# A change to a kernel

A Trainium2 kernel in raw Bass. Each change is traced through the code before it is run; then its result is given, and at the end why.

## The inputs

From the reference program:

~~~python
kernel_name = 'mk_decoder_postln_d1_seqx_r4_ed4d60'
~~~

The reference program's inputs, by name, type and shape:

~~~text
x: float32 [4, 512, 256]
ctx_1024: float32 [4, 512, 256]
L0_attn_Wq: float32 [256, 256]
L0_attn_Wk: float32 [256, 256]
L0_attn_Wv: float32 [256, 256]
L0_attn_Wo: float32 [256, 256]
L0_attn_gamma: float32 [16]
L0_ffn_weight: float32 [256, 256]
L0_ffn_bias: float32 [256]
~~~

## The kernel

This version passes the check below. Parts that the changes do not touch are left out, as marked.

~~~python
import concourse.bass as bass
from concourse import mybir
from contextlib import ExitStack
F32, F32R, BF16, I16 = mybir.dt.float32, mybir.dt.float32r, mybir.dt.bfloat16, mybir.dt.int16
ALU = mybir.AluOpType
ACT = mybir.ActivationFunctionType
AX = mybir.AxisListType
B, S, E, H = 4, 512, 256, 16
D = E // H
P = 128
T = S // P
C = E // P
HC = H // C
SCALE = D ** -0.5
EPS = 1e-5
FP8_MAX = 448.0
BLOCKS = 3
TOP_AT = (slice(0, 2), slice(0, 3, 2))
REST_AT = (slice(2, 3), slice(1, 2))
NORM = BLOCKS * D
ROWS = NORM + 4
HALF = P // 2
QUAD = HC // 2
WAYS = 2
SCORES = 3 * H // WAYS
SLOTS = 8
GROUP = 4
PACK = 1280
KEY_AT = {3: 0, 2: 512, 0: 896, 1: 1024}
CTX_AT = {0: 0, 1: 512, 3: 896, 2: 1024}
def past(n):
    return n + 1
def column(n):
    return 2 * (n % 2) + n % GROUP // 2
def stacked(n):
    g = n // GROUP
    return QUAD * (g // 2) + 2 * (n % GROUP // 2) + g % 2
def head(n):
    g = n // GROUP
    return HC * (g // 2) + 2 * column(n) + g % 2
def decoder_layer(nc, x, ctx_in, Wq, Wk, Wv, Wo, gamma, weight, bias, out):
    es = ExitStack()
    with es:
        def sb(name, shape, dt=F32):
            return es.enter_context(nc.sbuf_tensor(name, shape, dt))
        def ps(name, shape):
            return es.enter_context(nc.psum_tensor(name, shape, F32))
        def sem(name):
            return es.enter_context(nc.semaphore(name))
# ... lines 50 to 52 left out
        piece_dram = nc.dram_tensor("piece_dram", [B * 2 * C, BLOCKS, P, S], F32).ap()
        norm_dram = nc.dram_tensor("norm_dram", [B, 2, H, 2, S], F32).ap()
        w_low = {n: sb(n + "_low", [P, C, E], F32R) for n in ("wq", "wk", "wv")}
        wo_sb = sb("wo_sb", [P, C, E])
        ident = sb("ident", [P, P])
        gamma_bc = sb("gamma_bc", [P, H])
        head_of = sb("head_of", [P, HC])
        norm_w = sb("norm_w", [P, C, 32])
        q_scale = sb("q_scale", [P, C])
        clamp_lo = sb("clamp_lo", [P, H])
        clamp_hi = sb("clamp_hi", [P, H])
        neg_half = sb("neg_half", [P, T])
        bias_bc = sb("bias_bc", [P, E])
        c_in = sb("c_in", [P, T, E])
        xT_high = sb("xT_high", [P, C, S], F32R)
        xT_low = sb("xT_low", [P, C, S], F32R)
        w_high = {n: sb(n + "_high", [P, C, E], F32R) for n in ("wq", "wk", "wv")}
        cT = sb("cT", [P, C, S])
        piece = sb("piece", [P, 4, 2, S], F32R)
        square = sb("square", [P, 4, S])
        n_piece = sb("n_piece", [P, 2, S], F32R)
        q_stack = sb("q_stack", [P, H // 2, S], F32R)
        k_stack = sb("k_stack", [P, H // 2, S], F32R)
        v_sb = sb("v_sb", [P, T, H, 2 * D])
        e_sb = sb("e_sb", [P, SLOTS, PACK])
        gram = sb("gram", [P, PACK])
        oT = sb("oT", [P, C, S])
        y = sb("y", [P, T, E])
        x1 = sb("x1", [P, T, E])
# ... lines 82 to 92 left out
        x2b = sb("x2b", [P, B * T, E])
# ... lines 94 to 99 left out
        s_ps = [ps(f"s_ps{i}", [P, 2 * S]) for i in range(WAYS)]
        z_ps = ps("z_ps", [P, S])
        o_ps = ps("o_ps", [P, S])
        m_ps = [ps(f"m_ps{i}", [P, S]) for i in range(2)]
# ... lines 104 to 147 left out
        gram_act = sem("gram_act")
        v_act = sem("v_act")
        x2T_act = sem("x2T_act")
        scaled = sem("scaled")
        x_parts = sem("x_parts")
        w_tops = sem("w_tops")
        w_parts = sem("w_parts")
        rest_dve = sem("rest_dve")
        norm_rest = sem("norm_rest")
        clamped = sem("clamped")
        cT_dve = sem("cT_dve")
        added = sem("added")
        seen = sem("seen")
        normed = sem("normed")
        x2T_dve = sem("x2T_dve")
        step = sem("step")
        amax_dve = sem("amax_dve")
        scale_dve = sem("scale_dve")
        wT_dve = sem("wT_dve")
# ... lines 167 to 170 left out
        row_means = sem("row_means")
        masked = sem("masked")
        gram_masked = sem("gram_masked")
        var_ready = sem("var_ready")
# ... lines 175 to 193 left out
        def by_head(w):
            return w.rearrange("p k (c h d) -> p (k c) h d", c=C, d=D)
        def by_depth(w):
            return w.rearrange("p k (c d h) -> p (k c) h d", c=C, d=D)
        block = es.enter_context(nc.Block())
        @block.sync
        def _(sp):
            sp.dma_start(x2b[:, 0:T, :], x_rows[:, 0:T, :]).then_inc(x_in_ld[0], 16)
            sp.dma_start(gamma_bc[:], gamma.rearrange("(a h) -> a h", a=1).to_broadcast([P, H])).then_inc(gamma_in, 16)
            for s in (oT_act, x2T_act, x2T_dve, wo_mm, xat_mm, biased, added):
                sp.sem_inc(s, past(0))
            sp.dma_start(wn, weight.rearrange("(c p) n -> p c n", p=P)).then_inc(ffn_in, 16)
            sp.dma_start(bias_bc[:], bias.rearrange("(a h) -> a h", a=1).to_broadcast([P, E])).then_inc(ffn_in, 16)
            sp.dma_start(c_in[:], ctx_rows[:, 0:T, :]).then_inc(c_in_ld, 16)
            def cell_of(pb, u):
                return bass.ds(4 * pb + 2 * (u % 2) + u // 2, 1)
            def top_out(pb, u):
                sp.wait_ge(piece1, 4 * pb + u + 1)
                sp.dma_start(piece_dram[cell_of(pb, u)].rearrange("a i p s -> p (a i) s")[:, TOP_AT[u % 2], :],
                             piece[:, u, 0:1, :].bitcast(F32).to_broadcast([P, 2, S])).then_inc(piece_st[u], 16)
            def rest_out(pb, u):
                sp.wait_ge(rest_dve, 4 * pb + u + 1)
                sp.dma_start(piece_dram[cell_of(pb, u)].rearrange("a i p s -> p (a i) s")[:, REST_AT[u % 2], :],
                             piece[:, u, 1:2, :].bitcast(F32)).then_inc(piece_st[u], 16)
            def load(pb, u, first, heads=slice(0, QUAD), landed=None):
                c = u // 2
                if u == 0:
# ... lines 221 to 231 left out
            def norms_out(pb, c):
                sp.wait_ge(norm1, pb + 1)
                sp.wait_ge(norm_rest, pb + 1)
                for w in range(2):
                    at = 64 * c + 32 * w
                    sp.dma_start(norm_dram[bass.ds(pb, 1), w, c * HC:(c + 1) * HC].rearrange("a h i s -> (a h) i s"),
                                 n_piece[at:at + HC].bitcast(F32)).then_inc(norm_st, 16)
            def norms_back(pb, c, stored=64):
                sp.wait_ge(norm_st, 64 * pb + stored)
                src = norm_dram[bass.ds(pb, 1)].rearrange("a w (c z h) i s -> w c z i (a h) s", c=C, z=2)
                for w, stack in enumerate((k_stack, q_stack)):
                    for z in range(2):
                        at = HALF * z + NORM + 2 * (1 - w)
                        sp.dma_start(stack[at:at + 2, c * QUAD:(c + 1) * QUAD, :].bitcast(F32), src[w, c, z]).then_inc(norm_ld[c], 16)
            def rows_in(b):
                sp.dma_start(x2b[:, T * b:T * b + T, :], x_rows[:, T * b:T * b + T, :]).then_inc(x_in_ld[b], 16)
            def context_in(n):
                sp.wait_ge(cT_mm, 2 * n)
                sp.dma_start(c_in[:], ctx_rows[:, bass.ds(T * n, T), :]).then_inc(c_in_ld, 16)
# ... lines 251 to 290 left out
            for n in range(B * T // 2):
                sp.wait_ge(normed, 8 * B + 2 * (n + 1))
                sp.dma_start(out_rows[:, 2 * n:2 * n + 2, :], x2b[:, 2 * n:2 * n + 2, :]).then_inc(out_st, 16)
            sp.wait_ge(out_st, 16 * (B * T // 2))
        @block.tensor
        def _(pe):
            mm, tr = nc.tensor.matmul, nc.tensor.transpose
            def x_transposed(pb, c, close):
                pe.wait_ge(x_in_ld[pb], 16)
                if close:
                    pe.wait_ge(added, past(4 * (pb - 2) + c + 1))
                elif pb == 1:
                    pe.wait_ge(v_act, c + 1)
                for t in range(T):
                    last = tr(m_ps[c][:, t * P:(t + 1) * P], x2b[:, T * pb + t, c * P:(c + 1) * P], ident[:])
                last.then_inc(xT_mm, 1)
            def project(pb, u, bank, alone=False):
                side, c = u % 2, u // 2
                if u == 0:
                    pe.wait_ge(x_parts, 2 * pb + 2)
                elif c == 1 and not alone:
                    pe.wait_ge(squared, 4 * pb + u)
                    pe.wait_ge(rest_dve, 4 * pb + u)
                name = ("wk", "wq")[side]
                n = 0
                for k in range(C):
                    for w, a in ((w_high[name], xT_high), (w_high[name], xT_low), (w_low[name], xT_high)):
                        last = mm(bank[:, 0:S], w[:, k, c * P:(c + 1) * P], a[:, k, :],
                                  start=(n == 0), stop=(n == 3 * C - 1))
                        n += 1
                last.then_inc(proj_mm, 1)
            def norms(pb):
                pe.wait_ge(squared, 4 * pb + 4)
                pe.wait_ge(rest_dve, 4 * pb + 4)
                for c in range(C):
                    for side in range(2):
                        at = 64 * c + 32 * side
                        last = mm(m_ps[1][at:at + 32, :], norm_w[:, c, :], square[:, 2 * c + side, :], start=True, stop=True)
                last.then_inc(norm_mm, 1)
            def norms_first(c):
                pe.wait_ge(squared, 2 * c + 2)
                for side in range(2):
                    at = 64 * c + 32 * side
                    last = mm(o_ps[at:at + 32, :], norm_w[:, c, :], square[:, 2 * c + side, :], start=True, stop=True)
                last.then_inc((norm_first, norm_mm)[c], 1)
            def values(pb, n, first=False):
                if not first:
                    pe.wait_ge(gram_act, 3 * pb)
                    pe.wait_ge((rest_dve, norm_rest)[n], (4 * pb + 1, pb + 1)[n])
                    pe.wait_ge((x2T_act, x2T_dve)[n], past(pb - 1))
                for t in (2 * n, 2 * n + 1):
                    i = 0
                    for k in range(C):
                        for a, w in ((xT_high, w_high["wv"]), (xT_high, w_low["wv"]), (xT_low, w_high["wv"])):
                            last = mm(m_ps[n][:, (t % 2) * E:(t % 2 + 1) * E], a[:, k, t * P:(t + 1) * P],
                                      w[:, k, :], start=(i == 0), stop=(i == 3 * C - 1))
                            i += 1
                last.then_inc(v_mm, 1)
            def ctx_transposed(n, c, prep, first=False):
                pe.wait_ge(c_in_ld, 16 * (n + 1))
                if first and c == 0:
                    pe.wait_ge(squared, 5)
                    pe.wait_ge(rest_dve, 5)
                elif first:
                    pe.wait_ge(norm_rest, 2)
                elif c == 0:
                    pe.wait_ge(added, past(4 * n))
                elif prep:
                    pe.wait_ge(norm_rest, n + 2)
                else:
                    pe.wait_ge(added, past(4 * n - 2))
                for t in range(T):
                    last = tr(m_ps[c][:, t * P:(t + 1) * P], c_in[:, t, c * P:(c + 1) * P], ident[:])
                last.then_inc(cT_mm, 1)
            def context_gram(n, i):
# ... lines 366 to 368 left out
                if i == 2:
                    pe.wait_ge(gram_act, 3 * n + 1)
                for j in ((0,), (1, 3), (2,))[i]:
                    w, at = S - P * j, CTX_AT[j] - i * S
                    for k in range(C):
                        last = mm(m_ps[i % 2][:, at:at + w], cT[:, k, j * P:(j + 1) * P],
                                  cT[:, k, j * P:S], start=(k == 0), stop=(k == C - 1))
                last.then_inc(gram_mm, 1)
            def product(dst, p, h, j):
                w, n = P * (j + 1), stacked(2 * p + h)
                rows = slice(HALF * h, HALF * h + ROWS)
                return mm(dst, k_stack[rows, n, j * P:(j + 1) * P], q_stack[rows, n, 0:w], start=True, stop=True)
            def distances(b, p, first=False):
                if p in (0, HC // 2):
                    c = p // (HC // 2)
                    pe.wait_ge(norm_ld[c], 64 * (b + 1))
                    pe.wait_ge(*((stack_first, 64) if first and p == 0 else (stack_ld[c], 64 * (b + 1))))
                elif first and p == 1:
                    pe.wait_ge(stack_ld[0], 64)
                if not (first and p == 0):
                    pe.wait_ge(exp_done, SCORES * b + 3 * p)
                product(z_ps[:, 2 * P:4 * P], p, 1, 1).then_inc(z_half, 1)
                for h in range(2):
                    product(s_ps[0][:, h * S:(h + 1) * S], p, h, 3).then_inc(a_mm, 1)
                for h in range(2):
                    product(s_ps[1][:, h * S:h * S + 3 * P], p, h, 2)
                for h in range(2):
                    product(s_ps[1][:, h * S + 3 * P:(h + 1) * S], p, h, 0).then_inc(b_mm, 1)
                pe.wait_ge(z_half, HC * b + p + 1)
                product(z_ps[:, 0:2 * P], p, 0, 1).then_inc(z_mm, 1)
            def attend(b, g, js=(3, 2, 1, 0)):
                if js[0] == 3:
                    pe.wait_ge(masked, H * b + GROUP * (g + 1))
                    if g == 0:
                        pe.wait_ge(v_act, 2 * b + 2)
                        pe.wait_ge(oT_act, past(2 * b))
                    if g == 2:
                        pe.wait_ge(oT_act, past(2 * b + 1))
                for j in js:
                    w = P * (j + 1)
                    for n in range(GROUP * g, GROUP * g + GROUP):
                        slot, q = n % SLOTS, column(n)
                        last = mm(o_ps[32 * q:32 * q + 32, 0:w], v_sb[:, j, head(n), :], e_sb[:, slot, KEY_AT[j]:KEY_AT[j] + w],
                                  start=(g % 2 == 0 and j == 3), stop=(g % 2 == 1 and j == 0))
                if js[-1] == 0:
                    last.then_inc(exp_free, 1)
            def project_out(b, p, scores):
                if scores:
                    pe.wait_ge(v_act, 2 * b + 3 + p)
                else:
                    pe.wait_ge((x2T_act, x2T_dve)[p], past(b))
                pe.wait_ge(oT_act, past(2 * b + 2))
                for t in (2 * p, 2 * p + 1):
                    for c in range(C):
                        last = mm(m_ps[p][:, (t % 2) * E:(t % 2 + 1) * E], oT[:, c, t * P:(t + 1) * P],
                                  wo_sb[:, c, :], start=(c == 0), stop=(c == C - 1))
                last.then_inc(wo_mm, 1)
            def attend_context(b, p, prep=False, rows=None):
                if p == 0:
                    pe.wait_ge(gram_masked, b + 1)
                if p == 1:
                    pe.wait_ge(added, past(4 * b + 3))
                elif prep:
                    pe.wait_ge(squared, 4 * b + 9)
                    pe.wait_ge(rest_dve, 4 * b + 9)
                for t in rows or (2 * p, 2 * p + 1):
                    pe.wait_ge(normed, 8 * b + t + 1)
                    for j in range(t + 1):
                        at = CTX_AT[j] + P * (t - j)
                        last = mm(m_ps[0][:, (t % 2) * E:(t % 2 + 1) * E], gram[:, at:at + P], x1[:, j, :],
                                  start=(j == 0), stop=(j == t))
                if t % 2:
                    last.then_inc(xat_mm, 1)
            def x2_transposed(b, c, scores):
                if scores:
                    pe.wait_ge(gram_act, 3 * b + 6 - c)
                pe.wait_ge(normed, 8 * b + 8)
                for t in range(T):
                    last = tr(m_ps[c][:, t * P:(t + 1) * P], x2[:, t, c * P:(c + 1) * P], ident[:])
                last.then_inc(x2T_mm, 1)
            def period(n, scores, prep):
                if scores:
                    distances(n, 0)
                attend(n - 1, 3)
                if scores:
                    values(n, 0)
                    distances(n, 1)
                    values(n, 1)
                project_out(n - 1, 0, scores)
                if scores:
                    distances(n, 2)
                project_out(n - 1, 1, scores)
                if prep:
                    x_transposed(n + 1, 0, True)
                    x_transposed(n + 1, 1, True)
                if scores:
                    distances(n, 3)
                    attend(n, 0)
                if prep:
                    project(n + 1, 0, m_ps[0])
                if scores:
                    distances(n, 4)
                if prep:
                    project(n + 1, 1, m_ps[1])
                attend_context(n - 1, 0, prep)
                if scores:
                    distances(n, 5)
                    attend(n, 1)
                if prep:
                    project(n + 1, 2, m_ps[1])
                if scores:
                    distances(n, 6)
                attend_context(n - 1, 1, False, (2,))
                if prep:
                    project(n + 1, 3, m_ps[1])
                attend_context(n - 1, 1, False, (3,))
                if scores:
                    distances(n, 7)
                if prep:
                    norms(n + 1)
                if scores:
                    ctx_transposed(n, 0, prep)
                    attend(n, 2, (3, 2))
                    ctx_transposed(n, 1, prep)
                    attend(n, 2, (1, 0))
                    context_gram(n, 0)
                    context_gram(n, 1)
                    context_gram(n, 2)
                x2_transposed(n - 1, 0, scores)
                x2_transposed(n - 1, 1, scores)
            def warmed(times):
                for _ in range(times):
                    tr(o_ps[:, 0:P], ident[:], ident[:])
# ... lines 502 to 556 left out
            pe.wait_ge(ones_row_set, 1)
            tr(banks[5][0:1, 0:P], fin[:, 0:1], ident[:]).then_inc(amax_row, 1)
            pe.wait_ge(amax_top, 1)
            mm(banks[4][:, 0:1], ones_row, top, start=True, stop=True).then_inc(amax_spread, 1)
            pe.wait_ge(ident_scaled, 1)
            for n in range(B * T // 2):
# ... lines 563 to 579 left out
        def _(act):
            act_fn = nc.scalar.activation
            def x_transposed(pb, c):
                act.wait_ge(xT_mm, 2 * pb + c + 1)
                act.wait_ge(v_mm, 2 * pb)
                act_fn(xT_high[:, c, :], m_ps[c][:], ACT.Copy).then_inc(xT_act, 1)
            act.dma_start(w_raw["wk"], Wk.rearrange("(c p) n -> p c n", p=P)).then_inc(wk_in, 16)
            act.dma_start(w_raw["wq"], Wq.rearrange("(c p) n -> p c n", p=P)).then_inc(wq_in, 16)
            act.dma_start(w_raw["wv"], Wv.rearrange("(c p) n -> p c n", p=P)).then_inc(wv_in, 16)
            act.dma_start(wo_sb[:], Wo.rearrange("(c p) n -> p c n", p=P)).then_inc(wo_in, 16)
            def w_top(name, loaded):
                act.wait_ge(loaded, 16)
                dst, src = (by_depth(w_high[name]), by_head(w_raw[name])) if name != "wv" else (w_high[name][:], w_raw[name])
                act_fn(dst, src, ACT.Copy).then_inc(w_tops, 1)
            def piece_1(pb, u, bank):
                act.wait_ge(proj_mm, 4 * pb + u + 1)
                act.wait_ge(piece_st[u], 32 * pb)
                if u % 2 == 1:
                    act_fn(piece[:, u, 0, :], bank[:, 0:S], ACT.Copy, scale=q_scale[:, u // 2:u // 2 + 1]).then_inc(piece1, 1)
                else:
                    act_fn(piece[:, u, 0, :], bank[:, 0:S], ACT.Copy).then_inc(piece1, 1)
            def square_of(pb, u, bank):
                act.wait_ge(norm_mm, pb)
                act_fn(square[:, u, :], bank[:, 0:S], ACT.Square).then_inc(squared, 1)
            def pieces(pb, u, bank):
                piece_1(pb, u, bank)
                square_of(pb, u, bank)
            def norm_1(pb):
                act.wait_ge(norm_mm, pb + 1)
                act.wait_ge(norm_st, 64 * pb)
                act_fn(n_piece[:, 0, :], m_ps[1][:], ACT.Copy).then_inc(norm1, 1)
            def norm_1_first(c):
                act.wait_ge((norm_first, norm_mm)[c], 1)
                rows = slice(HALF * c, HALF * c + HALF)
                act_fn(n_piece[rows, 0, :], o_ps[rows, :], ACT.Copy).then_inc((norm1_first, norm1)[c], 1)
            def exps(b, p, parts=(0, 1, 2)):
                slot = 2 * p % SLOTS
                for i in parts:
                    if i == 0 and p % 2 == 0:
                        act.wait_ge(exp_free, 4 * b + p // 2 + 1)
                    if i < 2:
                        act.wait_ge((a_mm, b_mm)[i], H * b + 2 * p + 2)
                        act_fn(e_sb[:, slot:slot + 2, i * S:(i + 1) * S], s_ps[i][:].rearrange("p (h s) -> p h s", h=2),
                               ACT.Exp).then_inc(exp_done, 1)
                    else:
                        act.wait_ge(z_mm, HC * b + p + 1)
                        act_fn(e_sb[:, slot:slot + 2, 2 * S:PACK], z_ps[:].rearrange("p (h s) -> p h s", h=2),
                               ACT.Exp).then_inc(exp_done, 1)
            def heads_out(b, c):
                act.wait_ge(exp_free, 4 * b + 2 * c + 4)
                act.wait_ge(wo_mm, past(2 * b))
                act_fn(oT[:, c, :], o_ps[:], ACT.Copy).then_inc(oT_act, 1)
            def ctx_transposed(pb):
                act.wait_ge(cT_mm, 2 * pb + 1)
                act.wait_ge(gram_mm, 3 * pb)
                act_fn(cT[:, 0, :], m_ps[0][:], ACT.Copy).then_inc(cT_act, 1)
            def context_gram(pb, n):
                if n == 0:
                    act.wait_ge(xat_mm, past(2 * pb))
                act.wait_ge(gram_mm, 3 * pb + n + 1)
                a, z = n * S, min(n * S + S, PACK)
                act_fn(gram[:, a:z], m_ps[n % 2][:, 0:z - a], ACT.Copy).then_inc(gram_act, 1)
            def values(pb, n):
                act.wait_ge(exp_free, 4 * pb + 2)
                act.wait_ge(v_mm, 2 * pb + n + 1)
                for t in range(2):
                    dst = v_sb[:, 2 * n + t].rearrange("p (a r) (z d) -> p a r z d", r=2, z=2)
                    s = m_ps[n][:, t * E:(t + 1) * E].rearrange("p (a r d) -> p a r d", r=2, d=D)
                    for r in range(2):
                        last = act_fn(dst[:, :, r, r, :], s[:, :, r, :], ACT.Copy)
                last.then_inc(v_act, 1)
            def x2_transposed(b):
                act.wait_ge(x2T_mm, 2 * b + 1)
                act_fn(x2T[:, 0, bass.ds(S * b, S)], m_ps[0][:], ACT.Copy).then_inc(x2T_act, 1)
            def period(n, scores, prep):
                if scores:
                    exps(n, 0)
                heads_out(n - 1, 1)
                if scores:
                    values(n, 0)
                    exps(n, 1)
                    values(n, 1)
                    exps(n, 2)
                if prep:
                    x_transposed(n + 1, 0)
                    x_transposed(n + 1, 1)
                if scores:
                    exps(n, 3)
                if prep:
                    pieces(n + 1, 0, m_ps[0])
                if scores:
                    exps(n, 4)
                if prep:
                    pieces(n + 1, 1, m_ps[1])
                if scores:
                    exps(n, 5)
                    heads_out(n, 0)
                if prep:
                    pieces(n + 1, 2, m_ps[1])
                if scores:
                    exps(n, 6)
                if prep:
                    pieces(n + 1, 3, m_ps[1])
                if scores:
                    exps(n, 7, (0,))
                if prep:
                    norm_1(n + 1)
                if scores:
                    exps(n, 7, (1, 2))
                    ctx_transposed(n)
                    context_gram(n, 0)
                    context_gram(n, 1)
                    context_gram(n, 2)
                x2_transposed(n - 1)
# ... lines 694 to 740 left out
            def near(b):
                act_fn(x2_near[:, b], x2T[:, :, b * S:(b + 1) * S], ACT.Copy, scale=fin[:, 2:3]).then_inc(scaled, 1)
            near(0)
            near(1)
# ... lines 745 to 747 left out
            for n in range(B * T // 2):
                act.wait_ge(shift_ready, n + 1)
                for t in range(2):
                    at = 2 * n + t
                    act_fn(x2b[:, at, :], banks[n][:, t * E:(t + 1) * E], ACT.Identity, bias=shift[:, at:at + 1],
                           scale=row_rstd[:, at:at + 1]).then_inc(normed, 1)
        @block.vector
        def _(dve):
            done = [0]
            def link(ins):
                done[0] += 1
                ins.then_inc(step, 1)
                dve.wait_ge(step, done[0])
            def x_split(pb, c):
                dve.wait_ge(xT_act, 2 * pb + c + 1)
                nc.vector.tensor_tensor(xT_low[:, c, :], m_ps[c][:], xT_high[:, c, :].bitcast(F32), ALU.subtract).then_inc(x_parts, 1)
            def w_rest(name, n):
                dve.wait_ge(w_tops, n)
                if name == "wv":
                    nc.vector.tensor_tensor(w_low[name][:], w_raw[name], w_high[name][:].bitcast(F32), ALU.subtract).then_inc(w_parts, 1)
                else:
                    nc.vector.tensor_tensor(by_depth(w_low[name]), by_head(w_raw[name]), by_depth(w_high[name].bitcast(F32)),
                                            ALU.subtract).then_inc(w_parts, 1)
            def rests(pb, u, bank):
                dve.wait_ge(piece1, 4 * pb + u + 1)
                scale = q_scale[:, u // 2:u // 2 + 1] if u % 2 == 1 else 1.0
                dve.wait_ge(squared, 4 * pb + u + 1)
                nc.vector.scalar_tensor_tensor(piece[:, u, 1, :], bank[:, 0:S], scale, piece[:, u, 0, :].bitcast(F32),
                                               ALU.mult, ALU.subtract).then_inc(rest_dve, 1)
            def norm_rests(pb):
                dve.wait_ge(norm1, pb + 1)
                nc.vector.tensor_tensor(n_piece[:, 1, :], m_ps[1][:], n_piece[:, 0, :].bitcast(F32), ALU.subtract).then_inc(norm_rest, 1)
            def norm_rests_first(c):
                dve.wait_ge((norm1_first, norm1)[c], 1)
                rows = slice(HALF * c, HALF * c + HALF)
                nc.vector.tensor_tensor(n_piece[rows, 1, :], o_ps[rows, :], n_piece[rows, 0, :].bitcast(F32),
                                        ALU.subtract).then_inc((norm_rest_first, norm_rest)[c], 1)
            def clamp(b, h):
                dve.wait_ge(exp_done, SCORES * b + 3 * (h // 2) + 3)
                e = e_sb[:, h % SLOTS, :]
                nc.vector.tensor_scalar(e, e, clamp_hi[:, head(h):head(h) + 1], clamp_lo[:, head(h):head(h) + 1],
                                        ALU.min, ALU.max).then_inc(clamped, 1)
            def ctx_transposed(pb):
                dve.wait_ge(cT_mm, 2 * pb + 2)
                dve.wait_ge(gram_mm, 3 * pb)
                nc.vector.tensor_copy(cT[:, 1, :], m_ps[1][:]).then_inc(cT_dve, 1)
            def ln_add(b, n, p):
                dve.wait_ge((wo_mm, xat_mm)[n], past(2 * b + p + 1))
                res = x1[:, 2 * p:2 * p + 2, :] if n else x2b[:, bass.ds(T * b + 2 * p, 2), :]
                rows = y[:, 2 * p:2 * p + 2, :]
                nc.vector.tensor_tensor(rows, m_ps[p * (1 - n)][:].rearrange("p (t e) -> p t e", e=E),
                                        res, ALU.add).then_inc(added, 1)
            def ln_stats(p, rows):
                for t in range(2):
                    last = nc.vector.bn_stats(stats[:, 2 * p + t, :], rows[:, t, :])
                last.then_inc(seen, 1)
            def ln_aggr(p):
                for t in range(2):
                    last = nc.vector.bn_aggr(mean_var[:, 2 * p + t, :], stats[:, 2 * p + t, :])
                last.then_inc(seen, 1)
            def ln_var(p):
                nc.vector.tensor_scalar(var_eps[:, 2 * p:2 * p + 2], mean_var[:, 2 * p:2 * p + 2, 1], EPS, None,
                                        ALU.add).then_inc(var_ready, 1)
            def ln_sums(b, n, p):
                k = 4 * b + 2 * n
# ... lines 813 to 835 left out
            def x2_transposed(b):
                dve.wait_ge(x2T_mm, 2 * b + 2)
                nc.vector.tensor_copy(x2T[:, 1, bass.ds(S * b, S)], m_ps[1][:]).then_inc(x2T_dve, 1)
            def largest(b):
                dve.wait_ge(normed, 8 * b + 8)
                nc.vector.tensor_reduce(amax[:, bass.ds(b, 1)], x2[:], AX.XY, ALU.max,
                                        apply_absolute_value=True).then_inc(amax_dve, 1)
            def period(n, scores, prep):
                if scores:
                    clamp(n, 0)
                    clamp(n, 1)
                    clamp(n, 2)
                ln_sums(n - 1, 0, 0)
                if scores:
                    clamp(n, 3)
                ln_sums(n - 1, 0, 1)
                if prep:
                    x_split(n + 1, 0)
                    x_split(n + 1, 1)
                if scores:
                    clamp(n, 4)
                ln_out(n - 1, 0, 0)
                ln_out(n - 1, 0, 1)
                if scores:
                    clamp(n, 5)
                if prep:
                    rests(n + 1, 0, m_ps[0])
                if scores:
                    clamp(n, 6)
                    clamp(n, 7)
                ln_sums(n - 1, 1, 0)
                if prep:
                    rests(n + 1, 1, m_ps[1])
                if scores:
                    clamp(n, 8)
                    clamp(n, 9)
                    clamp(n, 10)
                    clamp(n, 11)
                if prep:
                    rests(n + 1, 2, m_ps[1])
                if scores:
                    clamp(n, 12)
                    clamp(n, 13)
                if prep:
                    rests(n + 1, 3, m_ps[1])
                ln_sums(n - 1, 1, 1)
                if prep:
                    norm_rests(n + 1)
                if scores:
                    clamp(n, 14)
                    clamp(n, 15)
                    ctx_transposed(n)
                ln_out(n - 1, 1, 0)
                ln_out(n - 1, 1, 1)
                largest(n - 1)
                if scores:
                    x2_transposed(n - 1)
            def quantise(src, scale, near, tmp, t):
                link(nc.vector.tensor_scalar(tmp.bitcast(I16), near.bitcast(I16), 0x7F80, None, ALU.bitwise_and))
                link(nc.vector.tensor_scalar(tmp, tmp, 2.0 ** -6, 1.5 * 2.0 ** 20, ALU.max, ALU.mult))
                for c in range(C):
                    last = nc.vector.scalar_tensor_tensor(t[:, c], src[:, c], scale, tmp[:, c], ALU.mult, ALU.add)
                return last
            nc.vector.memset(q_stack[:].bitcast(F32), 1.0).then_inc(ones_set, 1)
            dve.wait_ge(const_pool, 1)
            link(nc.vector.tensor_reduce(head_of[:, 0:HC], ident[:].rearrange("p (d h) -> p h d", h=HC), AX.X, ALU.add))
            link(nc.vector.memset(norm_w[:], 0.0))
            def norm_weights():
                dve.wait_ge(gamma_in, 16)
                for c in range(C):
                    link(nc.vector.scalar_tensor_tensor(norm_w[:, c, 0:HC], gamma_bc[:, c * HC:(c + 1) * HC], -SCALE, head_of[:, 0:HC],
                                                        ALU.mult, ALU.mult))
                    link(nc.vector.tensor_reduce(q_scale[:, c:c + 1], norm_w[:, c, :], AX.X, ALU.add))
                nc.vector.tensor_scalar(q_scale[:], q_scale[:], -2.0, None, ALU.mult).then_inc(const_dve, 1)
            def clamp_bounds():
                link(nc.vector.tensor_scalar(clamp_lo[:], gamma_bc[:], 0.0, None, ALU.is_lt))
                link(nc.vector.tensor_scalar(clamp_hi[:], clamp_lo[:], 3.0e38, 3.0e38, ALU.mult, ALU.mult))
                link(nc.vector.tensor_scalar(clamp_hi[:], clamp_hi[:], 1.0, None, ALU.add))
            def weight_transposed():
                dve.wait_ge(wT_mm, 1)
                nc.vector.tensor_copy(wT.rearrange("p c e -> p (c e)"), z_ps[:]).then_inc(wT_dve, 1)
            def weight_largest():
                dve.wait_ge(ffn_in, 32)
                nc.vector.tensor_reduce(amax[:, B:B + 1], wn, AX.XY, ALU.max, apply_absolute_value=True).then_inc(amax_dve, 1)
            def scale_of(col, dst):
                link(nc.vector.tensor_scalar(fin[:, col:col + 1], fin[:, col:col + 1], 1e-12, None, ALU.max))
                link(nc.vector.reciprocal(fin[:, 4:5], fin[:, col:col + 1]))
                nc.vector.tensor_scalar(dst, fin[:, 4:5], FP8_MAX, None, ALU.mult).then_inc(scale_dve, 1)
            def quantise_weight():
                dve.wait_ge(amax_all, 1)
# ... lines 926 to 928 left out
                near, tmp = (x2T[:, 0, h * S // 2:(h + 1) * S // 2].bitcast(BF16).rearrange("p (c e) -> p c e", c=C) for h in range(2))
                link(nc.vector.tensor_scalar(near, wT, fin[:, 3:4], None, ALU.mult))
                t = x2T[:, 1, 0:S].rearrange("p (c e) -> p c e", c=C)
                link(quantise(wT, fin[:, 3:4], near, tmp, t))
                nc.vector.tensor_tensor(wqT[:], t, tmp, ALU.subtract).then_inc(quant, 1)
            w_rest("wk", 1)
            x_split(0, 0)
            x_split(0, 1)
            w_rest("wq", 2)
            norm_weights()
            weight_largest()
            rests(0, 0, first_bank[0])
            rests(0, 1, first_bank[1])
            w_rest("wv", 3)
            norm_rests_first(0)
            rests(0, 2, first_bank[2])
            rests(0, 3, first_bank[3])
            weight_transposed()
            clamp_bounds()
            norm_rests_first(1)
            x_split(1, 0)
            x_split(1, 1)
            clamp(0, 0)
            clamp(0, 1)
            rests(1, 0, m_ps[0])
            clamp(0, 2)
            clamp(0, 3)
            rests(1, 1, m_ps[1])
            clamp(0, 4)
            clamp(0, 5)
            rests(1, 2, m_ps[1])
            clamp(0, 6)
# ... lines 961 to 978 left out
            dve.wait_ge(amax_dve, B + 1)
            nc.vector.tensor_reduce(fin[:, 0:1], amax[:, 0:B], AX.X, ALU.max).then_inc(amax_column, 1)
            x2_transposed(B - 1)
            dve.wait_ge(amax_row, 1)
            nc.vector.tensor_reduce(top, banks[5][0:1, 0:P], AX.X, ALU.max).then_inc(amax_top, 1)
            dve.wait_ge(amax_spread, 1)
            link(nc.vector.tensor_scalar(fin[:, 0:1], banks[4][:, 0:1], 1e-12, None, ALU.max))
            link(nc.vector.reciprocal(fin[:, 4:5], fin[:, 0:1]))
            nc.vector.tensor_scalar(fin[:, 2:3], fin[:, 4:5], FP8_MAX, None, ALU.mult).then_inc(scale_dve, 1)
            dve.wait_ge(scale_dve, 2)
            link(nc.vector.tensor_scalar(fin[:, 5:6], fin[:, 2:3], fin[:, 3:4], 1.0e17, ALU.mult, ALU.min))
            nc.vector.tensor_scalar(ident_s, ident[:], fin[:, 5:6], None, ALU.mult).then_inc(ident_scaled, 1)
            nc.vector.scalar_tensor_tensor(fin[:, 10:11], fin[:, 5:6], EPS, fin[:, 5:6], ALU.mult, ALU.mult).then_inc(scale_dve, 1)
            def quantised(b):
                dve.wait_ge(scaled, b + 1)
                quantise(x2T[:, :, b * S:(b + 1) * S], fin[:, 2:3], x2_near[:, b], magic[:, b], total[:, b]).then_inc(quant_parts, 1)
                dve.wait_ge(quant_parts, b + 1)
                nc.vector.tensor_tensor(x2q[:, b], total[:, b], magic[:, b], ALU.subtract).then_inc(x2_quant, 1)
            def row_statistics(n):
                dve.wait_ge(ffn_mm, n + 1)
                for t in range(2):
                    last = nc.vector.bn_stats(row_stat[:, 2 * n + t, :], banks[n][:, t * E:(t + 1) * E])
                last.then_inc(row_stats, 1)
            def row_mean(n):
                dve.wait_ge(row_stats, n + 1)
                for t in range(2):
                    last = nc.vector.bn_aggr(row_mv[:, 2 * n + t, :], row_stat[:, 2 * n + t, :])
                last.then_inc(row_means, 1)
            def row_variance(n):
                rows = slice(2 * n, 2 * n + 2)
                dve.wait_ge(row_means, n + 1)
                dve.wait_ge(scale_dve, 3)
                nc.vector.tensor_scalar(row_var[:, rows], row_mv[:, rows, 1], fin[:, 10:11], None,
                                        ALU.add).then_inc(var_ready, 1)
            def shifted(n):
                rows = slice(2 * n, 2 * n + 2)
                dve.wait_ge(rstd_ready, 4 * B + n + 1)
                nc.vector.scalar_tensor_tensor(shift[:, rows], row_mv[:, rows, 0], -1.0, row_rstd[:, rows],
                                               ALU.mult, ALU.mult).then_inc(shift_ready, 1)
            PAIRS = B * T // 2
# ... lines 1019 to 1031 left out
            quantised(2)
            rows_closed(2)
            rows_closed(3)
            quantised(3)
            for n in range(4, PAIRS + 2):
                rows_closed(n)
        @block.gpsimd
        def _(pool):
            g = nc.gpsimd
            def mask(b, h):
                pool.wait_ge(clamped, H * b + h + 1)
                e = e_sb[:, h % SLOTS, :]
                blocks = e[:, 384:1280].rearrange("p (a f) -> p a f", f=P)[:, 0:7:3, :]
                g.affine_select(out=blocks, in_=blocks, compare_op=ALU.is_gt, fill=0.0, base=0,
                                pattern=[[0, 3], [-1, P]], channel_multiplier=1)
                block0 = e[:, KEY_AT[0]:KEY_AT[0] + P]
                g.affine_select(out=block0, in_=block0, compare_op=ALU.is_gt, fill=0.0, base=0,
                                pattern=[[-1, P]], channel_multiplier=1).then_inc(masked, 1)
            def gram_mask(pb):
                pool.wait_ge(gram_act, 3 * pb + 3)
                for j in range(T):
                    blk = gram[:, CTX_AT[j]:CTX_AT[j] + P]
                    last = g.affine_select(out=blk, in_=blk, compare_op=ALU.is_ge, fill=0.0, base=0,
                                           pattern=[[1, P]], channel_multiplier=-1)
                last.then_inc(gram_masked, 1)
            def rstds(k, p):
                pool.wait_ge(var_ready, k + 1)
                g.tensor_tensor(rstd[:, 2 * p:2 * p + 2], var_eps[:, 2 * p:2 * p + 2], neg_half[:, 0:2], ALU.pow).then_inc(rstd_ready, 1)
            def biased_x2(b):
                pool.wait_ge(normed, 8 * b + 8)
                g.tensor_tensor(x2b[:, bass.ds(T * b, T), :], x2[:], bias_bc[:].rearrange("p (a e) -> p a e", a=1).to_broadcast([P, T, E]),
                                ALU.add).then_inc(biased, 1)
            def period(n, scores):
                if scores:
                    mask(n, 0)
                    mask(n, 1)
                    mask(n, 2)
                    mask(n, 3)
                rstds(4 * n - 4, 0)
                rstds(4 * n - 3, 1)
                if scores:
                    for h in range(4, 14):
                        mask(n, h)
                rstds(4 * n - 2, 0)
                rstds(4 * n - 1, 1)
                if scores:
                    mask(n, 14)
                    mask(n, 15)
                    gram_mask(n)
                biased_x2(n - 1)
            g.memset(ident[:], 0.0).then_inc(const_step, 1)
            pool.wait_ge(const_step, 1)
            g.affine_select(out=ident[:], in_=ident[:], compare_op=ALU.not_equal, fill=1.0, base=0,
                            pattern=[[-1, P]], channel_multiplier=1).then_inc(const_pool, 1)
            g.memset(k_stack[:].bitcast(F32), 1.0).then_inc(ones_set, 1)
            g.memset(v_sb[:], 0.0).then_inc(const_pool, 1)
            g.memset(neg_half[:], -0.5).then_inc(exp_free, 2)
            pool.wait_ge(amax_dve, 1)
            g.partition_all_reduce(fin[:, 1:2], amax[:, B:B + 1], P, bass.bass_isa.ReduceOp.max).then_inc(amax_all, 1)
            pool.wait_ge(exp_free, 2)
            g.tensor_tensor(row_var[:, 0:2], neg_half[:, 0:2], neg_half[:, 0:2], ALU.mult).then_inc(const_step, 1)
            pool.wait_ge(const_step, 2)
            g.tensor_tensor(row_rstd[:, 0:2], row_var[:, 0:2], neg_half[:, 0:2], ALU.pow)
            mask(0, 0)
            mask(0, 1)
            mask(0, 2)
            mask(0, 3)
            mask(0, 4)
            mask(0, 5)
            mask(0, 6)
            mask(0, 7)
            mask(0, 8)
            mask(0, 9)
            mask(0, 10)
            mask(0, 11)
            mask(0, 12)
            mask(0, 13)
            mask(0, 14)
            mask(0, 15)
            gram_mask(0)
            for n in range(1, B + 1):
                period(n, n < B)
            for n in range(B * T // 2):
                rows = slice(2 * n, 2 * n + 2)
                pool.wait_ge(var_ready, 4 * B + n + 1)
                g.tensor_tensor(row_rstd[:, rows], row_var[:, rows], neg_half[:, 0:2], ALU.pow).then_inc(rstd_ready, 1)
_INS = ["x", "ctx_1024", "L0_attn_Wq", "L0_attn_Wk", "L0_attn_Wv", "L0_attn_Wo", "L0_attn_gamma", "L0_ffn_weight",
        "L0_ffn_bias"]
def kernel(**inputs):
# ... lines 1121 to 1125 left out
    for name in _INS:
        a = _np.ascontiguousarray(inputs[name])
        arrays[f"in_{name}"] = a
        args.append(nc.dram_tensor(f"in_{name}", a.shape, mybir.dt.from_np(a.dtype), kind="ExternalInput").ap())
    out = nc.dram_tensor("out_x", (B, S, E), F32, kind="ExternalOutput").ap()
# ... lines 1131 to 1134 left out
~~~

## The check

Each version is built for the chip and then run in the instruction-level simulator with its race detector on. The run must end, and the outputs must be finite and agree with the reference within bounds. A version can fail by a data race, a semaphore race, a deadlock, NaN or inf, wrong values, a read of memory that it has not written, or a refusal by the build. The simulator fills memory that was never written with NaN and refuses most reads of bytes that still belong to an earlier tile.

## Change 1, to the kernel above

~~~diff
--- before.py
+++ after.py
@@ -26,8 +26,11 @@
 SLOTS = 8
 GROUP = 4
 PACK = 1280
-KEY_AT = {3: 0, 2: 512, 0: 896, 1: 1024}
+KEY_AT = {3: 0, 1: 512, 2: 768, 0: 1152}
+POS = (1, 0, 2, 3)
 CTX_AT = {0: 0, 1: 512, 3: 896, 2: 1024}
+def queries(j):
+    return slice(0, P * (j + 1)) if j else slice(POS[0] * P, POS[0] * P + P)
 def past(n):
     return n + 1
 def column(n):
@@ -61,6 +64,7 @@
         q_scale = sb("q_scale", [P, C])
         clamp_lo = sb("clamp_lo", [P, H])
         clamp_hi = sb("clamp_hi", [P, H])
+        upper = sb("upper", [P, H, P])
         neg_half = sb("neg_half", [P, T])
         bias_bc = sb("bias_bc", [P, E])
         c_in = sb("c_in", [P, T, E])
@@ -154,7 +158,8 @@
         w_parts = sem("w_parts")
         rest_dve = sem("rest_dve")
         norm_rest = sem("norm_rest")
-        clamped = sem("clamped")
+        bounds_set = sem("bounds_set")
+        upper_set = sem("upper_set")
         cT_dve = sem("cT_dve")
         added = sem("added")
         seen = sem("seen")
@@ -302,7 +307,7 @@
                 elif pb == 1:
                     pe.wait_ge(v_act, c + 1)
                 for t in range(T):
-                    last = tr(m_ps[c][:, t * P:(t + 1) * P], x2b[:, T * pb + t, c * P:(c + 1) * P], ident[:])
+                    last = tr(m_ps[c][:, POS[t] * P:(POS[t] + 1) * P], x2b[:, T * pb + t, c * P:(c + 1) * P], ident[:])
                 last.then_inc(xT_mm, 1)
             def project(pb, u, bank, alone=False):
                 side, c = u % 2, u // 2
@@ -342,7 +347,7 @@
                     i = 0
                     for k in range(C):
                         for a, w in ((xT_high, w_high["wv"]), (xT_high, w_low["wv"]), (xT_low, w_high["wv"])):
-                            last = mm(m_ps[n][:, (t % 2) * E:(t % 2 + 1) * E], a[:, k, t * P:(t + 1) * P],
+                            last = mm(m_ps[n][:, (t % 2) * E:(t % 2 + 1) * E], a[:, k, POS[t] * P:(POS[t] + 1) * P],
                                       w[:, k, :], start=(i == 0), stop=(i == 3 * C - 1))
                             i += 1
                 last.then_inc(v_mm, 1)
@@ -375,9 +380,9 @@
                                   cT[:, k, j * P:S], start=(k == 0), stop=(k == C - 1))
                 last.then_inc(gram_mm, 1)
             def product(dst, p, h, j):
-                w, n = P * (j + 1), stacked(2 * p + h)
+                n, at = stacked(2 * p + h), POS[j] * P
                 rows = slice(HALF * h, HALF * h + ROWS)
-                return mm(dst, k_stack[rows, n, j * P:(j + 1) * P], q_stack[rows, n, 0:w], start=True, stop=True)
+                return mm(dst, k_stack[rows, n, at:at + P], q_stack[rows, n, queries(j)], start=True, stop=True)
             def distances(b, p, first=False):
                 if p in (0, HC // 2):
                     c = p // (HC // 2)
@@ -408,7 +413,7 @@
                     w = P * (j + 1)
                     for n in range(GROUP * g, GROUP * g + GROUP):
                         slot, q = n % SLOTS, column(n)
-                        last = mm(o_ps[32 * q:32 * q + 32, 0:w], v_sb[:, j, head(n), :], e_sb[:, slot, KEY_AT[j]:KEY_AT[j] + w],
+                        last = mm(o_ps[32 * q:32 * q + 32, queries(j)], v_sb[:, j, head(n), :], e_sb[:, slot, KEY_AT[j]:KEY_AT[j] + w],
                                   start=(g % 2 == 0 and j == 3), stop=(g % 2 == 1 and j == 0))
                 if js[-1] == 0:
                     last.then_inc(exp_free, 1)
@@ -420,7 +425,7 @@
                 pe.wait_ge(oT_act, past(2 * b + 2))
                 for t in (2 * p, 2 * p + 1):
                     for c in range(C):
-                        last = mm(m_ps[p][:, (t % 2) * E:(t % 2 + 1) * E], oT[:, c, t * P:(t + 1) * P],
+                        last = mm(m_ps[p][:, (t % 2) * E:(t % 2 + 1) * E], oT[:, c, POS[t] * P:(POS[t] + 1) * P],
                                   wo_sb[:, c, :], start=(c == 0), stop=(c == C - 1))
                 last.then_inc(wo_mm, 1)
             def attend_context(b, p, prep=False, rows=None):
@@ -619,11 +624,11 @@
                         act.wait_ge(exp_free, 4 * b + p // 2 + 1)
                     if i < 2:
                         act.wait_ge((a_mm, b_mm)[i], H * b + 2 * p + 2)
-                        act_fn(e_sb[:, slot:slot + 2, i * S:(i + 1) * S], s_ps[i][:].rearrange("p (h s) -> p h s", h=2),
+                        act_fn(e_sb[:, slot:slot + 2, KEY_AT[3 - i]:KEY_AT[3 - i] + S], s_ps[i][:].rearrange("p (h s) -> p h s", h=2),
                                ACT.Exp).then_inc(exp_done, 1)
                     else:
                         act.wait_ge(z_mm, HC * b + p + 1)
-                        act_fn(e_sb[:, slot:slot + 2, 2 * S:PACK], z_ps[:].rearrange("p (h s) -> p h s", h=2),
+                        act_fn(e_sb[:, slot:slot + 2, KEY_AT[1]:KEY_AT[2]], z_ps[:].rearrange("p (h s) -> p h s", h=2),
                                ACT.Exp).then_inc(exp_done, 1)
             def heads_out(b, c):
                 act.wait_ge(exp_free, 4 * b + 2 * c + 4)
@@ -784,9 +789,15 @@
                                         ALU.subtract).then_inc((norm_rest_first, norm_rest)[c], 1)
             def clamp(b, h):
                 dve.wait_ge(exp_done, SCORES * b + 3 * (h // 2) + 3)
-                e = e_sb[:, h % SLOTS, :]
-                nc.vector.tensor_scalar(e, e, clamp_hi[:, head(h):head(h) + 1], clamp_lo[:, head(h):head(h) + 1],
-                                        ALU.min, ALU.max).then_inc(clamped, 1)
+                e = e_sb[:, h % SLOTS, :].rearrange("p (a f) -> p a f", a=2)
+                n = head(h)
+                low = clamp_lo[:, n:n + 1]
+                whole = e[:, :, 0:3 * P]
+                nc.vector.tensor_scalar(whole, whole, clamp_hi[:, n:n + 1], low, ALU.min, ALU.max)
+                twice = upper[:, n, :].rearrange("p (a f) -> p a f", a=1).to_broadcast([P, 2, P])
+                outer, inner = e[:, :, 3 * P:4 * P], e[:, :, 4 * P:5 * P]
+                nc.vector.scalar_tensor_tensor(outer, outer, low, twice, ALU.max, ALU.min)
+                nc.vector.scalar_tensor_tensor(inner, inner, low, twice, ALU.max, ALU.min).then_inc(masked, 1)
             def ctx_transposed(pb):
                 dve.wait_ge(cT_mm, 2 * pb + 2)
                 dve.wait_ge(gram_mm, 3 * pb)
@@ -910,7 +921,7 @@
             def clamp_bounds():
                 link(nc.vector.tensor_scalar(clamp_lo[:], gamma_bc[:], 0.0, None, ALU.is_lt))
                 link(nc.vector.tensor_scalar(clamp_hi[:], clamp_lo[:], 3.0e38, 3.0e38, ALU.mult, ALU.mult))
-                link(nc.vector.tensor_scalar(clamp_hi[:], clamp_hi[:], 1.0, None, ALU.add))
+                nc.vector.tensor_scalar(clamp_hi[:], clamp_hi[:], 1.0, None, ALU.add).then_inc(bounds_set, 1)
             def weight_transposed():
                 dve.wait_ge(wT_mm, 1)
                 nc.vector.tensor_copy(wT.rearrange("p c e -> p (c e)"), z_ps[:]).then_inc(wT_dve, 1)
@@ -937,6 +948,7 @@
             w_rest("wq", 2)
             norm_weights()
             weight_largest()
+            clamp_bounds()
             rests(0, 0, first_bank[0])
             rests(0, 1, first_bank[1])
             w_rest("wv", 3)
@@ -944,10 +956,10 @@
             rests(0, 2, first_bank[2])
             rests(0, 3, first_bank[3])
             weight_transposed()
-            clamp_bounds()
             norm_rests_first(1)
             x_split(1, 0)
             x_split(1, 1)
+            dve.wait_ge(upper_set, 1)
             clamp(0, 0)
             clamp(0, 1)
             rests(1, 0, m_ps[0])
@@ -1038,15 +1050,6 @@
         @block.gpsimd
         def _(pool):
             g = nc.gpsimd
-            def mask(b, h):
-                pool.wait_ge(clamped, H * b + h + 1)
-                e = e_sb[:, h % SLOTS, :]
-                blocks = e[:, 384:1280].rearrange("p (a f) -> p a f", f=P)[:, 0:7:3, :]
-                g.affine_select(out=blocks, in_=blocks, compare_op=ALU.is_gt, fill=0.0, base=0,
-                                pattern=[[0, 3], [-1, P]], channel_multiplier=1)
-                block0 = e[:, KEY_AT[0]:KEY_AT[0] + P]
-                g.affine_select(out=block0, in_=block0, compare_op=ALU.is_gt, fill=0.0, base=0,
-                                pattern=[[-1, P]], channel_multiplier=1).then_inc(masked, 1)
             def gram_mask(pb):
                 pool.wait_ge(gram_act, 3 * pb + 3)
                 for j in range(T):
@@ -1062,21 +1065,9 @@
                 g.tensor_tensor(x2b[:, bass.ds(T * b, T), :], x2[:], bias_bc[:].rearrange("p (a e) -> p a e", a=1).to_broadcast([P, T, E]),
                                 ALU.add).then_inc(biased, 1)
             def period(n, scores):
-                if scores:
-                    mask(n, 0)
-                    mask(n, 1)
-                    mask(n, 2)
-                    mask(n, 3)
-                rstds(4 * n - 4, 0)
-                rstds(4 * n - 3, 1)
-                if scores:
-                    for h in range(4, 14):
-                        mask(n, h)
-                rstds(4 * n - 2, 0)
-                rstds(4 * n - 1, 1)
-                if scores:
-                    mask(n, 14)
-                    mask(n, 15)
+                for k in range(4 * n - 4, 4 * n):
+                    rstds(k, k % 2)
+                if scores:
                     gram_mask(n)
                 biased_x2(n - 1)
             g.memset(ident[:], 0.0).then_inc(const_step, 1)
@@ -1086,28 +1077,16 @@
             g.memset(k_stack[:].bitcast(F32), 1.0).then_inc(ones_set, 1)
             g.memset(v_sb[:], 0.0).then_inc(const_pool, 1)
             g.memset(neg_half[:], -0.5).then_inc(exp_free, 2)
+            pool.wait_ge(bounds_set, 1)
+            wide = clamp_hi[:].rearrange("p (h a) -> p h a", a=1).to_broadcast([P, H, P])
+            g.affine_select(out=upper[:], in_=wide, compare_op=ALU.is_gt, fill=0.0,
+                            base=0, pattern=[[0, H], [-1, P]], channel_multiplier=1).then_inc(upper_set, 1)
             pool.wait_ge(amax_dve, 1)
             g.partition_all_reduce(fin[:, 1:2], amax[:, B:B + 1], P, bass.bass_isa.ReduceOp.max).then_inc(amax_all, 1)
             pool.wait_ge(exp_free, 2)
             g.tensor_tensor(row_var[:, 0:2], neg_half[:, 0:2], neg_half[:, 0:2], ALU.mult).then_inc(const_step, 1)
             pool.wait_ge(const_step, 2)
             g.tensor_tensor(row_rstd[:, 0:2], row_var[:, 0:2], neg_half[:, 0:2], ALU.pow)
-            mask(0, 0)
-            mask(0, 1)
-            mask(0, 2)
-            mask(0, 3)
-            mask(0, 4)
-            mask(0, 5)
-            mask(0, 6)
-            mask(0, 7)
-            mask(0, 8)
-            mask(0, 9)
-            mask(0, 10)
-            mask(0, 11)
-            mask(0, 12)
-            mask(0, 13)
-            mask(0, 14)
-            mask(0, 15)
             gram_mask(0)
             for n in range(1, B + 1):
                 period(n, n < B)
~~~

### Trace

1. Hunks, in order.
 - Constants: `KEY_AT` becomes 3:0, 1:512, 2:768, 0:1152, and `POS` and `queries(j)` are new.
 - New SBUF tensor `upper` [P, 16, 128] fp32.
 - Semaphore `clamped` goes; `bounds_set` and `upper_set` come.
 - PE: `x_transposed` writes columns by `POS[t]`; `values`, `product`, `attend` and `project_out` index by `POS` or `queries(j)`.
 - ACT: `exps` destinations in `e_sb`.
 - DVE: `clamp` becomes three instructions and increments `masked`; `clamp_bounds` ends on `bounds_set`, runs earlier, and a wait on `upper_set` precedes `clamp(0, 0)`.
 - Pool: `mask` and all its calls go, `rstds` are looped, and `upper` is built by one `affine_select`.

2. Does the column permutation close? Tokens of block 0 go to columns 128:256, block 1 to 0:128, and blocks 2 and 3 stay. `x_split`, `project`, squares, norms and `heads_out` use all 512 columns, so the order carries through pieces and stacks. `values` reads `POS[t]` and writes `v_sb` by true block. `product` takes keys at `POS[j] * P`. `project_out` reads `oT` at `POS[t]` and writes natural rows, where `ln_add` adds natural `x2b`. `stacks` and part of `load` are left out; the printed piece DMAs move full S rows. Consistent.

3. Are the query sets still right? Before, key block j met query blocks 0..j.
 - j=0: `slice(128, 256)`, block 0.
 - j=1: 0:256, blocks 1 and 0.
 - j=2: 0:384, blocks 1, 0, 2.
 - j=3: everything.
 Widths are 128, 256, 384, 512, equal to the destinations in `s_ps`, `z_ps` and `P * (j + 1)` in `attend`. The j=3 matmul with `start` still covers all 512 columns of its quadrant before the narrower ones add, so the accumulation bits are as before.

4. Do the `exps` ranges match? i=0 writes 0:512 (j=3). i=1 writes 768:1280: the first 384 columns of `s_ps[1]` per head are j=2 (768:1152), the last 128 are j=0 (1152:1280). i=2 writes 512:768 from 256 columns of `z_ps`, j=1. All 1280 columns are written, without overlap.

5. Diagonals. j=3: position 3, 384:512. j=1: block 1 at position 0, 512:640. j=2: position 2, 768+256=1024:1152. j=0: 1152:1280. With `a=2` the halves are 640 wide, so `outer` is 384:512 and 1024:1152, `inner` is 512:640 and 1152:1280, and `whole` is 0:384 and 640:1024. The second part of `whole` holds j=1 against block 0 and j=2 against blocks 1 and 0, all off the diagonal. Exactly the four diagonals get the mask.

6. Is the fused mask equal to the old pair? `upper[p, h, f]` is `clamp_hi[h]` where p − f > 0, else 0, the old condition. `clamp_lo` is 0 or 1; `clamp_hi` is then 1 or overflows to infinity, as before. With low ≤ high, min(max(e, low), high) equals max(min(e, high), low). On masked elements min(max(e, low), 0) is 0, since e is an exponential and low is not negative. An infinite bound in `upper` is selected, as `affine_select` selected entries before, and min discards it. Index: `upper` is built over the h of `clamp_hi` and read at `head(h)`, as the bounds are. Values hold.

7. Legality. `scalar_tensor_tensor` gets two SBUF tensors and an SBUF pointer scalar, all starting at partition 0; the Trainium skill warns of two inputs starting in different quadrants, and these do not. Shapes are [P, 2, 128] throughout. Pool reads and writes SBUF only; `wide` is [P, 16, 128] with a step-0 last dim, matching the two pattern entries.

8. Who writes the new bytes first? Pool waits `bounds_set` ≥ 1, incremented by the last `clamp_bounds` instruction, whose predecessors are linked. `clamp_bounds` reads `gamma_bc` after the `gamma_in` wait in `norm_weights`, earlier on DVE. DVE waits `upper_set` ≥ 1 before `clamp(0, 0)`. Losing the `link` on the last `clamp_hi` write raises a question: does a clamp read it unsynchronised? The chain DVE → `bounds_set` → Pool → `upper_set` → DVE covers it.

9. Could that chain deadlock? Before `clamp_bounds` DVE needs weights, x transposes, `const_pool`, `gamma_in` and `ffn_in`. Pool issues the identity and the memsets before its new wait, so nothing needed there lies behind it. `amax_all` comes after; part of `quantise_weight` is left out, but its wait follows `clamp_bounds` on DVE. No cycle.

10. `masked` counts: one increment per clamp, 16 per b. `attend(0, 0)` waits 4, `attend(1, 1)` waits 24, `attend(3, 3)` waits 64; the last clamp gives 64. Only the `inner` instruction increments. Can `whole` or `outer` be unfinished? The three touch disjoint columns, and the Trainium skill calls the VectorE queue strict FIFO, the next op starting once the pipe empties unless not held. All three start in quadrant 0 with SBUF operands. `ln_stats` relies on the same last-instruction increment. ACT refills a slot after `exp_free`, which follows PE's reads. Closed, with this as the more delicate spot.

11. Removed Pool waits. The `mask` waits on `clamped` also placed DVE progress ahead of `rstds`. `rstds(4n-2, 0)` now overwrites `rstd[:, 0:2]` after `var_ready` alone; that increment is issued by DVE after `ln_out(n-1, 0, ·)` in `period`, so the ordering stays through DVE, as far as the partly left-out `ln_out` shows. k % 2 gives 0, 1, 0, 1 as before. `gram_mask(0)` still waits `gram_act` ≥ 3, and `biased_x2` still waits `normed`.

12. Space: `upper` adds 16·128·4 = 8192 bytes. The printed tensors come to 177144 bytes per partition; with `x2` (4096) and `x2T` (16384), if they are their own tensors, 197624, plus 8192 is 205816 against about 212992. Lines 82 to 92 and 94 to 99 are left out, so the total cannot be formed. Semaphores grow by one.

13. Weighing: layout, mask algebra, counts and ordering all close. The riskiest new access is DVE's read of `upper` and `clamp_hi`, closed by `dve.wait_ge(upper_set, 1)`. The remaining doubt is unseen SBUF allocation. The forecast is a pass.

Verdict before the run: it passes the check (chance of passing: 86 in 100).

### Result

The version passed the check. It also gave the right result on a Trainium2 chip.

## Why change 1 passed

A near version deadlocked:

~~~text
DeadlockException: Deadlock detected!
simulate(): machine quiescent with 21 timeline(s) still parked — deadlock:
  core 0 I-180: parked on SemWait { wait: SyncWait { sync_type: semaphore, id: 159, ant_name: Some("rest_dve"), wait_mode: sem_ge_imm, wait_value: Some(9), wait_reg: None }, receive_overhead_ns: 0 }
  core 0 I-1886: parked on SemWait { wait: SyncWait { sync_type: semaphore, id: 135, ant_name: Some("a_mm"), wait_mode: sem_ge_reg, wait_value: None, wait_reg: Some("Activation_tmp_1883") }, receive_overhead_ns: 8 }
[cut]
~~~

From that version to this one:

~~~diff
--- before.py
+++ after.py
@@ -1066,4 +1066,6 @@
                                 ALU.add).then_inc(biased, 1)
             def period(n, scores):
+                for k in range(4 * n - 4, 4 * n):
+                    rstds(k, k % 2)
                 if scores:
                     gram_mask(n)
~~~

Replacing the Pool masks meant rewriting `period` on that queue, and `rstds` was interleaved with them. The line that keeps the rewrite right is `for k in range(4 * n - 4, 4 * n):` with `rstds(k, k % 2)`. It is the only call that raises `rstd_ready` before the final row loop. Periods 1 to 4 give 16 increments, the 4 * B that `shifted` counts from.

The near version differs only by lacking those two lines. Its message shows a wait on `rest_dve` for 9. Two printed waits fit, and the message does not name the engine: `sp.wait_ge(rest_dve, 4 * pb + u + 1)` in `rest_out(2, 0)` and `pe.wait_ge(rest_dve, 4 * b + 9)` in `attend_context(0, 0, True)`. Eight increments come from `rests(0, ...)` and `rests(1, ...)`; the ninth is `rests(2, 0, m_ps[0])`, which DVE issues in `period(1, ...)` after `ln_out(0, 0, 0)` and `ln_out(0, 0, 1)`. The body of `ln_out` is left out, but it is likely where DVE waits on `rstd_ready`, which then stays at 0. ACT, parked on `a_mm`, likely waits for scores that PE issues after its own block.

The rule, from the code and the message: a `wait_ge` whose count can no longer be reached because its producer is gone never passes. Here the counts and the k % 2 halves are as before, while `masked` moves to DVE with one increment per clamp.

The trace in hindsight. Step 11 came nearest to what decided the case: it checked that the looped `rstds` keeps the halves 0, 1, 0, 1 and that `rstds(4n-2, 0)` still waits on `var_ready`. It did not count the 16 `rstd_ready` increments, nor say that DVE's path to `rests(n + 1, 0, ...)` likely depends on them. Steps 8, 9 and 10 close the other new orderings soundly; the `masked` targets 4, 24 and 64 recount. Step 12's 177144 and 205816 bytes also recount, but its total rested on left-out lines; the pass settles that the allocation fits. Step 2 leaned on left-out `stacks` and `load`, and step 11 on left-out `ln_out`; the passing run bears out the results they assumed.

To carry over. When work moves off a queue and its loop is rewritten, count the semaphore increments of the calls that shared that loop, and follow each to the engine that waits on it.
